# A change to a kernel

A Trainium2 kernel in Tile. Each change is traced through the code before it is run; then its result is given, and at the end why.

## The inputs

The reference program's inputs, by name, type and shape:

~~~text
L0_attn_a_x: float32 [8, 1024, 256]
L0_attn_a_delta_W: float32 [256, 256]
L0_attn_a_delta_b: float32 [256]
L0_attn_a_B_W: float32 [16, 256]
L0_attn_a_B_b: float32 [16]
L0_attn_a_C_W: float32 [16, 256]
L0_attn_a_C_b: float32 [16]
L0_attn_a_A_log: float32 [256, 16]
L0_attn_a_dt_bias: float32 [256]
L0_attn_a_tau: float32 [16]
L0_attn_a_Wi_W: float32 [16, 256]
L0_attn_a_Wi_b: float32 [16]
L0_attn_a_Wr_W: float32 [16, 16]
L0_attn_a_sel_W: float32 [256, 16]
L0_attn_a_sel_b: float32 [256]
L0_attn_a_h0: float32 [1, 16]
L0_attn_b_Wq: float32 [256, 256]
L0_attn_b_Wk: float32 [256, 256]
L0_attn_b_Wv: float32 [256, 256]
L0_attn_b_Wf: float32 [16, 256]
L0_attn_b_Wg1: float32 [16, 256]
L0_attn_b_Wg2: float32 [256, 16]
L0_attn_b_ln_w: float32 [256]
L0_attn_b_Wo: float32 [256, 256]
L0_ffn_Wr: float32 [256, 8]
L0_ffn_W1: float32 [8, 256, 1024]
L0_ffn_W2: float32 [8, 1024, 256]
~~~

## The kernel

This version passes the check below. Parts that the changes do not touch are left out, as marked.

~~~python
from contextlib import ExitStack
from itertools import chain
import concourse.bass as bass
import concourse.tile as tile
from concourse import mybir
from concourse.masks import make_identity
from concourse._compat import with_exitstack
F32 = mybir.dt.float32
F32R = mybir.dt.float32r
BF16 = mybir.dt.bfloat16
I32 = mybir.dt.int32
AF = mybir.ActivationFunctionType
ALU = mybir.AluOpType
AX = mybir.AxisListType
PSUM = bass.MemoryType.PSUM
DRAM = bass.MemoryType.DRAM
IOA = bass.IndirectOffsetOnAxis
P = 128
D = 256
L = 1024
NJ = L // P
NS = 16
# ... lines 23 to 25 left out
C_M, C_R, C_P, C_ID = 256, 257, 258, 259
EPS = 1e-5
BIG = 16384.0
def drain(gen):
    for _ in gen:
        pass
class Builder:
    def __init__(self, ctx, tc, aps, out):
        self.ctx, self.tc, self.nc = ctx, tc, tc.nc
        self.a = aps
        self.out = out
        self.x = aps["x"]
        self.NB = self.x.shape[0]
# ... lines 39 to 49 stand in the diff
        self.ident = T("ident", [P, P])
        make_identity(nc, self.ident)
        self.mhalf = T("mhalf", [P, NJ])
        nc.vector.memset(self.mhalf, -0.5)
        self.ones = T("ones", [P, P])
        nc.vector.memset(self.ones, 1.0)
        self.onesb = T("onesb", [P, P], BF16)
        nc.vector.memset(self.onesb, 1.0)
        self.trib = T("trib", [P, P], BF16)
        nc.vector.memset(self.trib, 1.0)
        nc.gpsimd.affine_select(
            self.trib, self.trib, pattern=[[1, P]], compare_op=ALU.is_ge,
            fill=0.0, base=0, channel_multiplier=-1,
# ... lines 63 to 67 left out
        nc.vector.tensor_scalar(self.tokbig, self.tokbig, BIG, None, ALU.add)
# ... lines 69 to 84 left out
        for i in range(2):
            self.disp.append(dr.tile([NE * self.CAP, RW], F32, name=f"disp{i}", tag=f"disp{i}"))
        self.x2 = dr.tile([self.NTOK, D], F32, name="x2", tag="x2")
        self.xres = dr.tile([self.NTOK, D], F32, name="xres", tag="xres")
        self.cdram = dr.tile([NB, NS, L], F32, name="cdram", tag="cdram")
# ... lines 90 to 101 left out
    def scatter(self, dst, nrows, idx, src, group):
        nc, tc = self.nc, self.tc
        s = nc.gpsimd.indirect_dma_start(
            dst, IOA(idx, 0), src, None, bounds_check=nrows - 1, oob_is_err=False
        )
        tc.declare_no_dep(s.ins, group=group, reason="each scatter writes rows of its own")
        tc.add_to_no_dep_group(group, s.ins)
    def ln_stats(self, pool, x3, tag, n=NJ):
        nc = self.nc
        st = pool.tile([P, n, 6], F32, name=f"st_{tag}", tag=f"st_{tag}")
        mv = pool.tile([P, n, 2], F32, name=f"mv_{tag}", tag=f"mv_{tag}")
        rs = pool.tile([P, n], F32, name=f"rs_{tag}", tag=f"rs_{tag}")
        nb = pool.tile([P, n], F32, name=f"nb_{tag}", tag=f"nb_{tag}")
        for j in range(n):
            nc.vector.bn_stats(st[:, j, :], x3[:, j, 0:D])
            if j % 4 == 3:
                yield
        for j in range(n):
            nc.vector.bn_aggr(mv[:, j, :], st[:, j, :])
        nc.vector.tensor_scalar(rs, mv[:, :, 1], EPS, None, ALU.add)
        nc.vector.tensor_scalar(nb, mv[:, :, 0], -1.0, None, ALU.mult)
        nc.gpsimd.tensor_tensor(rs, rs, self.mhalf[:, 0:n], ALU.pow)
        nc.gpsimd.tensor_tensor(nb, nb, rs, ALU.mult)
        yield
        return nb, rs
    def ssm_pools(self):
        tc = self.tc
        s = self.ssm_ctx = ExitStack()
        self.ssm_c = s.enter_context(tc.tile_pool(name="ssm_c", bufs=1))
        self.p1 = s.enter_context(tc.tile_pool(name="ssm_1", bufs=1))
        self.p2 = s.enter_context(tc.tile_pool(name="ssm_2", bufs=2))
        self.p3 = s.enter_context(tc.tile_pool(name="ssm_3", bufs=3))
        self.psu = s.enter_context(tc.tile_pool(name="ps_u", bufs=3, space=PSUM))
        self.psy = s.enter_context(tc.tile_pool(name="ps_y", bufs=1, space=PSUM))
        self.psm = s.enter_context(tc.tile_pool(name="ps_m", bufs=1, space=PSUM))
    def ssm_setup(self):
        nc, a = self.nc, self.a
# ... lines 139 to 163 stand in the diff
        self.mask = T("mask", [P, 2, NS])
        self.invA = T("invA", [P, 2, NS])
        nc.scalar.activation(amag, al, AF.Exp)
        nc.vector.tensor_scalar(self.negA, amag, -1.0, None, ALU.mult)
        nc.vector.tensor_scalar(self.mask, amag, 1e-6, None, ALU.is_lt)
        nc.vector.tensor_scalar(amag, amag, 1e-6, None, ALU.max)
        nc.vector.reciprocal(amag, amag)
        nc.vector.scalar_tensor_tensor(self.invA, self.mask, 1.0, amag, ALU.subtract, ALU.mult)
        self.dbias = T("dbias", [P, 2])
        nc.vector.tensor_tensor(self.dbias, db, dtb, ALU.add)
        self.diag = T("diag", [P, 2 * NS, P])
        mcnt = T("mcnt", [P, 1])
        nc.vector.tensor_reduce(mcnt, self.mask, AX.XY, ALU.add)
        mp = self.psm.tile([P, 512], F32, name="mp", tag="m")
        nc.tensor.matmul(mp[0:1, 0:1], mcnt, self.ones[:, 0:1], start=True, stop=True)
        self.mflag = T("mflag", [1, 1], I32)
        nc.vector.tensor_copy(self.mflag, mp[0:1, 0:1])
        rp = self.psm.tile([P, 512], F32, name="rp", tag="m")
        nc.tensor.matmul(rp[:NS, 0:1], wrT, self.h0, start=True, stop=True)
        self.cellb = T("cellb", [NS, 1])
        nc.vector.tensor_tensor(self.cellb, rp[:NS, 0:1], wib, ALU.add)
        nc.vector.tensor_scalar(self.cellb, self.cellb, 2.0, None, ALU.mult)
        self.rtau = T("rtau", [NS, 1])
        nc.vector.tensor_scalar(self.rtau, tau, 0.1, 10.0, ALU.max, ALU.min)
        nc.vector.reciprocal(self.rtau, self.rtau)
        nc.vector.tensor_scalar(self.rtau, self.rtau, 0.1, None, ALU.mult)
    def set_diag(self, col):
        for i in range(2 * NS):
# ... lines 192 to 229 stand in the diff
        cp = psm.tile([P, 512], F32, name=f"cp{b}", tag="m")
        for k in range(2):
            nc.tensor.matmul(cp[:NS, 0:1], self.wiT[:, k, :], gc[:, k : k + 1], start=(k == 0), stop=(k == 1))
        nh = p2.tile([NS, 1], F32, name=f"nh{b}", tag="nh")
        nc.scalar.activation(nh, cp[:NS, 0:1], AF.Exp, bias=self.cellb, scale=2.0)
        nc.vector.tensor_scalar(nh, nh, 1.0, None, ALU.add)
        nc.vector.reciprocal(nh, nh)
        nc.vector.tensor_scalar(nh, nh, -2.0, 1.0, ALU.mult, ALU.add)
        nc.vector.tensor_tensor(nh, nh, self.h0, ALU.subtract)
        nc.vector.scalar_tensor_tensor(nh, nh, self.rtau, self.h0, ALU.mult, ALU.add)
        yield
        sp = psm.tile([P, 512], F32, name=f"sp{b}", tag="m")
        for k in range(2):
            nc.tensor.matmul(sp[:, k : k + 1], self.selT[:, k * P : (k + 1) * P], nh, start=True, stop=True)
        sel = p2.tile([P, 2], F32, name=f"sel{b}", tag="sel")
        nc.vector.tensor_tensor(sel, sp[:, 0:2], self.selb, ALU.add)
        nc.scalar.activation(sel, sel, AF.Exp, scale=-1.0)
        nc.vector.tensor_scalar(sel, sel, 1.0, None, ALU.add)
        nc.vector.reciprocal(sel, sel)
        S["sel"] = sel
        yield
        dw = p1.tile([P, 2, D], F32, name=f"dw{b}", tag="dw")
        bc = p1.tile([P, 2, 2 * NS], F32, name=f"bc{b}", tag="bc")
# ... lines 253 to 288 stand in the diff
                        start=(k == 0), stop=(k == 1),
# ... lines 290 to 299 stand in the diff
            nc.gpsimd.tensor_tensor(dl[:, e, :], dl[:, e, :], l1[:, e, :], ALU.add)
            nc.scalar.activation(l1[:, e, :], w[:, e, :], AF.Identity, bias=1.0)
            yield
# ... lines 303 to 312 stand in the diff
            for g in list(bg):
                if next(g, self) is self:
                    bg.remove(g)
        def ld_c(b, n):
            cbcs[b, n] = p3.tile([P, L], F32, name=f"cbc{b}_{n}", tag="cbc", bufs=4)
            nc.sync.dma_start(cbcs[b, n], self.cdram[b, n].partition_broadcast(P))
        def mk_u(b, n, js):
            S = SS[b]
            if (b, n) not in uts:
                uts[b, n] = p2.tile([P, NJ, D], F32, name=f"ut{b}_{n}", tag="ut")
            for j in js:
                nc.scalar.activation(
                    uts[b, n][:, j, :], S["xn"][:, j, :], AF.Copy, scale=S["bt"][:, j, n : n + 1]
                )
        def mk_a(b, n, dh):
            av = avs[b, n, dh] = p3.tile([P, L], F32, name=f"a{b}_{n}_{dh}", tag="av", bufs=4)
            nc.scalar.activation(av, SS[b]["dl"][:, dh, :], AF.Exp, scale=self.negA[:, dh, n : n + 1])
        def mk_t(b, n, dh, hf):
            u = us[b, n, dh, hf] = self.psu.tile([P, 512], F32, name=f"u{b}_{n}_{dh}_{hf}", tag="u")
            for q in range(4):
                nc.tensor.transpose(
                    u[:, q * P : (q + 1) * P], uts[b, n][:, hf * 4 + q, dh * P : (dh + 1) * P], self.ident
                )
        def mk_y(b, n, dh, hf):
            if (b, dh) not in ys:
                ys[b, dh] = self.psy.tile([P, L], F32, name=f"y{b}_{dh}", tag=f"y{dh}")
            c0 = hf * 512
            nc.tensor.matmul(
                ys[b, dh][:, c0 : c0 + 512], self.diag[:, dh * NS + n, :], hvs[b, n, dh][:, c0 : c0 + 512],
                start=(n == 0), stop=(n == NS - 1),
            )
            if hf == 1:
                del hvs[b, n, dh]
                if n == NS - 1:
                    S = SS[b]
                    if dh == 0:
                        S["yT"] = p1.tile([P, 2, L], F32, name=f"yT{b}", tag="w")
                    nc.scalar.activation(
                        S["yT"][:, dh, :], ys.pop((b, dh)), AF.Copy, scale=S["sel"][:, dh : dh + 1]
                    )
                    if dh == 1:
                        bg.append(finish(b, SS.pop(b)))
        def scan_half(b, n, dh, hf):
            av, hv, u = avs[b, n, dh], hvs[b, n, dh], us.pop((b, n, dh, hf))
            c0 = hf * 512
            if masked:
                nc.vector.tensor_tensor(u, SS[b]["dl"][:, dh, c0 : c0 + 512], u, ALU.mult)
            else:
                nc.vector.scalar_tensor_tensor(u, av[:, c0 : c0 + 512], -1.0, u, ALU.add, ALU.mult)
            nc.vector.tensor_tensor_scan(
# ... lines 363 to 371 stand in the diff
        mk_t(*units[0], 1)
        LAG = 4
        NU = len(units)
        for i in range(NU + LAG):
            if i < NU:
                b, n, dh = units[i]
                if n == 0 and dh == 0:
# ... lines 379 to 385 stand in the diff
                    ld_c(b + 1, 1)
                if i + 2 - dh < NU:
                    nx = units[i + 2 - dh]
                    mk_u(nx[0], nx[1], range(4 * dh, 4 * dh + 4))
                if i + 2 < NU:
                    mk_a(*units[i + 2])
            for hf in range(2):
                if i + 1 < NU:
                    mk_t(*units[i + 1], hf)
                if i >= LAG:
                    mk_y(*units[i - LAG], hf)
            if i < NU:
                hvs[b, n, dh] = p3.tile([P, L], F32, name=f"h{b}_{n}_{dh}", tag="hv", bufs=7)
                for hf in range(2):
                    scan_half(b, n, dh, hf)
                nc.gpsimd.tensor_tensor(hvs[b, n, dh], hvs[b, n, dh], cbcs[b, n], ALU.mult)
                avs.pop((b, n, dh))
# ... lines 403 to 405 left out
    def ssm_out(self, b, S, masked, then):
        nc = self.nc
        yT = S["yT"]
        rows = self.p2.tile([P, NJ, RW], F32, name=f"rows{b}", tag="rows")
        xres = self.xres[b * L : (b + 1) * L, :].rearrange("(j p) d -> p j d", p=P)
        nc.sync.dma_start(rows[:, :, 0:D], (self.x[b] if masked else self.xres[b * L : (b + 1) * L, :]).rearrange("(j p) d -> p j d", p=P))
        for q in range(4):
            tp = self.psm.tile([P, 512], F32, name=f"yt{b}_{q}", tag="m")
            for i in range(2):
                for dh in range(2):
                    j = 2 * q + i
                    nc.tensor.transpose(
                        tp[:, i * D + dh * P : i * D + (dh + 1) * P], yT[:, dh, j * P : (j + 1) * P], self.ident
                    )
            nc.vector.tensor_tensor(
                rows[:, 2 * q : 2 * q + 2, 0:D], tp.rearrange("p (i d) -> p i d", d=D),
                rows[:, 2 * q : 2 * q + 2, 0:D], ALU.add,
            )
            yield
        if masked:
            nc.sync.dma_start(xres, rows[:, :, 0:D])
        elif self.stop == "x1":
            nc.sync.dma_start(self.out[b * L : (b + 1) * L, :].rearrange("(j p) d -> p j d", p=P), rows[:, :, 0:D])
        if not masked:
            yield from self.router(b, rows, 0, self.x2, self.p2, self.psm, "m")
    def router(self, b, rows, i, dst, pool, psm, tag):
        nc = self.nc
        NT = NJ
        disp, base = self.disp[i], self.bases[i]
        nb, rs = yield from self.ln_stats(pool, rows, "r")
        eng = nc.vector if b == self.NB - 1 else nc.gpsimd
        lgs = pool.tile([P, NT, NE], F32, name=f"lgs{i}_{b}", tag="r_lgs")
        for qt in range(4):
            j0 = 2 * qt
            t = pool.tile([P, 2, D], F32, name=f"t{i}_{b}_{qt}", tag="rt", bufs=1)
            for q in range(2):
                j = j0 + q
                eng.tensor_scalar(
                    t[:, q, :], rows[:, j, 0:D], rs[:, j : j + 1], nb[:, j : j + 1], ALU.mult, ALU.add
                )
            yield
            tT = pool.tile([P, 2, 256], F32, name=f"tT{i}_{b}_{qt}", tag="rt2", bufs=1)
            tp = psm.tile([P, 512], F32, name=f"rtp{i}_{b}_{qt}", tag=tag)
            for k in range(2):
                for q in range(2):
                    nc.tensor.transpose(
                        tp[:, k * 256 + q * P : k * 256 + (q + 1) * P], t[:, q, k * P : (k + 1) * P], self.ident
                    )
            nc.scalar.copy(tT.rearrange("p k t -> p (k t)"), tp)
            eng.tensor_tensor(t, t, rows[:, j0 : j0 + 2, 0:D], ALU.add)
            nc.sync.dma_start(
                dst[b * L + j0 * P : b * L + (j0 + 2) * P, :].rearrange("(j p) d -> p j d", p=P), t
            )
            yield
            lg = psm.tile([P, 512], F32, name=f"lg{i}_{b}_{qt}", tag=tag)
# ... lines 461 to 466 left out
            nc.vector.tensor_copy(
                lgs[:, j0 : j0 + 2, :].rearrange("p j e -> p (j e)"), lg[:, 0 : 2 * NE]
            )
            yield
        def S(name, shape, dt=F32):
            return pool.tile(shape, dt, name=f"{name}{i}_{b}", tag=f"r_{name}")
        def bc(ap):
# ... lines 474 to 479 left out
        nc.vector.tensor_tensor(ex, lgs, bc(mx), ALU.subtract)
# ... lines 481 to 483 left out
        nc.vector.tensor_reduce(se, ex, AX.X, ALU.add)
# ... lines 485 to 487 left out
        nc.vector.tensor_tensor(sc, sc, bj(self.rank), ALU.mult)
        nc.vector.tensor_reduce(mx, sc, AX.X, ALU.max)
        oh = S("oh", [P, NT, NE])
        nc.vector.tensor_tensor(oh, sc, bc(mx), ALU.is_equal)
# ... lines 492 to 495 left out
        for j in range(NT):
            nc.vector.tensor_tensor(ohc[:, j + 1, :], ohc[:, j, :], ohb[:, j, :], ALU.add)
        yield
        pp = psm.tile([P, 512], F32, name=f"pp{i}_{b}", tag=tag)
# ... lines 500 to 504 left out
        nc.vector.tensor_tensor(pos, pp[:, 0:W].rearrange("p (j e) -> p j e", e=NE), bj(base), ALU.add)
        nc.vector.tensor_tensor(base, base, pp[:, W : W + NE], ALU.add)
        kp = S("kp", [P, NT, NE])
        nc.vector.tensor_tensor(kp, pos, bj(self.elim), ALU.is_lt)
        nc.vector.tensor_tensor(kp, kp, oh, ALU.mult)
        nc.vector.tensor_tensor(pos, pos, oh, ALU.mult)
        kept = S("kept", [P, NT])
        flat = S("flat", [P, NT])
        nc.vector.tensor_reduce(kept, kp, AX.X, ALU.add)
        nc.vector.tensor_reduce(flat, pos, AX.X, ALU.add)
        tb = self.tokbig[:, b * NT : (b + 1) * NT]
        nc.vector.tensor_tensor(flat, flat, tb, ALU.subtract)
        nc.vector.tensor_tensor(flat, flat, kept, ALU.mult)
        nc.vector.tensor_tensor(flat, flat, tb, ALU.add)
        ix = S("ix", [P, NT], I32)
        nc.vector.tensor_copy(ix, flat)
        nc.vector.tensor_copy(rows[:, :, C_M], nb)
        nc.vector.tensor_copy(rows[:, :, C_R], rs)
        nc.vector.tensor_copy(rows[:, :, C_ID].bitcast(I32), self.tok[:, b * NT : (b + 1) * NT])
        yield
        for j in range(NT):
            self.scatter(disp[:, :], NE * self.CAP, ix[:, j : j + 1], rows[:, j, :], f"disp{i}")
            if j % 2:
# ... lines 528 to 556 stand in the diff
        s = self.gla_ctx = ExitStack()
        cp = s.enter_context(tc.tile_pool(name="gla_c", bufs=1))
        self.g1 = s.enter_context(tc.tile_pool(name="gla_1", bufs=1))
        self.g2 = s.enter_context(tc.tile_pool(name="gla_2", bufs=2))
        self.pa = s.enter_context(tc.tile_pool(name="ps_a", bufs=2, space=PSUM))
        self.pc = s.enter_context(tc.tile_pool(name="ps_c", bufs=1, space=PSUM))
        def T(name, shape, dt=F32):
            return cp.tile(shape, dt, name=name, tag=name)
        def split(name, src, shape):
            hi, lo = T(name + "h", shape, F32R), T(name + "l", shape, F32R)
            nc.scalar.copy(hi, src)
            nc.vector.tensor_tensor(lo, src, hi.bitcast(F32), ALU.subtract)
            return hi, lo
        scr = self.g2.tile([P, NJ, RW], F32, name="scr", tag="gx", bufs=2).rearrange("p j c -> p (j c)")
# ... lines 571 to 575 left out
        raw = self.g2.tile([P, NJ, RW], F32, name="wqkvr", tag="gx", bufs=2)
# ... lines 577 to 596 left out
        nc.vector.tensor_scalar(raw, raw, 0.5, None, ALU.mult)
# ... lines 598 to 623 left out
        nc.vector.tensor_tensor(
            self.wg2[32:48, :], wg2r[32:48, :], wg2h[32:48, :].bitcast(F32), ALU.subtract
# ... lines 626 to 635 left out
        for i in range(2):
            nc.vector.tensor_reduce(self.par[:, i : i + 1], bd[:, i::2, 0], AX.X, ALU.add)
# ... lines 638 to 673 left out
        self.fdram = self.dr.tile([self.NB, 2, 64 * 3 * P], BF16, name="fdram", tag="fdram")
        self.adram = self.dr.tile([self.NB, 2, 64 * 3 * P], BF16, name="adram", tag="adram")
# ... lines 676 to 679 left out
        for k in range(2):
            nc.vector.tensor_scalar(wor[:, k, :], wor[:, k, :], lw[:, k : k + 1], None, ALU.mult)
# ... lines 682 to 687 left out
        nc.vector.tensor_tensor(
            self.wo, wor, cm[:, 0:D].unsqueeze(1).to_broadcast([P, 2, D]), ALU.subtract
# ... lines 690 to 700 left out
    def gla_load(self, b, S):
        xt = S["xt"] = self.g2.tile([P, NJ, RW], F32, name=f"gx{b}", tag="gx", bufs=2)
        self.nc.sync.dma_start(
            xt[:, :, 0:D], self.x2[b * L : (b + 1) * L, :].rearrange("(j p) d -> p j d", p=P)
        )
    def gla_pre(self, b, hf):
        t = self.gts[b, hf] = self.g1.tile([P, 4, D], F32, name=f"gt{b}_{hf}", tag="gt")
        r0 = b * L + hf * 512
        self.nc.sync.dma_start(t, self.x2[r0 : r0 + 512, :].rearrange("(j p) d -> p j d", p=P))
    def gla_prep(self, b, hf, S):
# ... lines 711 to 714 left out
        nb, rs = yield from self.ln_stats(g1, t, "g", 4)
        for q in range(4):
            nc.gpsimd.tensor_scalar(
                t[:, q, :], t[:, q, :], rs[:, q : q + 1], nb[:, q : q + 1], ALU.mult, ALU.add
# ... lines 719 to 721 left out
        for _ in range(self.lagp):
# ... lines 723 to 726 left out
        for k in range(2):
            tp = pa.tile([P, 512], F32, name=f"gtp{b}_{k}_{hf}", tag="a")
            for q in range(4):
                nc.tensor.transpose(tp[:, q * P : (q + 1) * P], t[:, q, k * P : (k + 1) * P], self.ident)
            nc.scalar.copy(th[:, k, :], tp)
            nc.vector.tensor_tensor(tl[:, k, :], tp, th[:, k, :].bitcast(F32), ALU.subtract)
            yield
        if (b, hf) != (self.NB - 1, 1):
# ... lines 735 to 746 left out
        nc.vector.tensor_tensor(g1T[64:80, :], fp[64:80, :], gh[64:80, :].bitcast(F32), ALU.subtract)
        yield
        yield
        zp = pa.tile([P, 512], F32, name=f"gz{b}_{hf}", tag="a")
        for q in range(4):
            nc.tensor.transpose(
                zp[:, q * 16 : (q + 1) * 16], fT[96:112, q * P : (q + 1) * P], self.ident[96:112, 96:112]
# ... lines 754 to 756 left out
        nc.vector.tensor_scalar(f, zp[:, 0:64], 0.0, None, ALU.min)
        nc.scalar.activation(w, zp[:, 0:64], AF.Abs)
        nc.scalar.activation(w, w, AF.Exp, scale=-1.0)
        H["f"], H["w"] = f, w
        yield
    def gla_cum(self, b, hf, H):
# ... lines 763 to 765 left out
        l1 = g1.tile([P, 64], F32, name=f"fl{b}_{hf}", tag="fl")
        nc.scalar.activation(l1, w, AF.Ln, bias=1.0)
        nc.vector.tensor_tensor(f, f, l1, ALU.subtract)
        nc.vector.tensor_scalar(l1, w, 1.0, -1.0, ALU.add, ALU.add)
        nc.vector.tensor_tensor(w, w, l1, ALU.subtract)
        nc.vector.tensor_tensor(f, f, w, ALU.subtract)
# ... lines 772 to 776 left out
    def silu(self, z, parts):
# ... lines 778 to 780 left out
        for out, r, cols in parts:
            nc.vector.scalar_tensor_tensor(out, th[r, cols], 1.0, z[r, cols], ALU.add, ALU.mult)
    def gla_proj(self, b, hf, S):
# ... lines 784 to 831 left out
        for pr in range(2):
            tp = pa.tile([P, 512], F32, name=f"kTp{b}_{hf}_{pr}", tag="a")
# ... lines 834 to 901 left out
    def phase_gla(self):
# ... lines 903 to 906 left out
        NB = self.NB
        SS = {0: {}}
        drain(self.gla_prep(0, 0, SS[0]))
        next(setup)
        self.gla_st(0, SS[0])
        drain(self.gla_proj(0, 0, SS[0]))
        units = [(b, hf, i) for b in range(NB) for hf in range(2) for i in range(8)]
        NU = len(units)
        Ws, Ps, sbs, kvs, ovs, its, ogs, prs = {}, {}, {}, {}, {}, {}, {}, {}
# ... lines 916 to 964 left out
            pt = Ps[n] = g2.tile([P, 512], F32, name=f"P{n}", tag="P")
# ... lines 966 to 975 left out
        def mk_sb(n):
            st = SS[units[n][0]]["st"]
            sb = sbs[n] = g2.tile([P, 2, P], F32, name=f"sb{n}", tag="sb", bufs=3)
            nc.vector.tensor_tensor(
                sb, st, self.bdmask.rearrange("p h v -> p (h v)").unsqueeze(1).to_broadcast([P, 2, P]), ALU.mult
            )
        def upd(n):
            b, hf, i = units[n]
            S = SS[b]
            st = S["st"]
            for blk in range(2):
                nc.vector.scalar_tensor_tensor(
                    st[:, blk], st[:, blk], S[hf]["dec"][:, blk, i : i + 1], kvs[n // 2][:, blk, i % 2, :],
                    ALU.mult, ALU.add,
# ... lines 990 to 992 left out
        def mk_i(n):
            b, hf, i = units[n]
# ... lines 995 to 998 left out
            for blk in range(2):
                nc.tensor.matmul(
                    its[n // 2][:, blk, c, :], sb[:, blk], SS[b][hf]["qt"][:, blk, i * 64 : (i + 1) * 64],
                    start=True, stop=True,
                )
        def mk_o(n):
            b, hf, i = units[n]
            H, q, c = SS[b][hf], i // 2, i % 2
# ... lines 1007 to 1019 left out
            it = g2.tile([P, 2, 2, 64], F32, name=f"is{n}", tag="is", bufs=1)
# ... lines 1021 to 1025 left out
            nc.vector.tensor_tensor(o, o, it, ALU.add)
            og = ogs[n // 2] = g2.tile([P, 2, P], F32, name=f"og{n}", tag="og", bufs=4)
            nc.vector.scalar_tensor_tensor(
                og, H["gate"][:, :, q * P : (q + 1) * P], 1.0, o.rearrange("p k c t -> p k (c t)"), ALU.add, ALU.mult
            )
        def mk_st(m):
# ... lines 1032 to 1037 left out
            st6, mv, rs = prs[m // 2]
            og = ogs[m]
            tp = pa.tile([P, 512], F32, name=f"otp{m}", tag="a")
            for k in range(2):
                nc.tensor.transpose(tp[:, k * P : (k + 1) * P], og[:, k, :], self.ident)
            nc.vector.bn_stats(st6[:, m % 2, :], tp[:, 0:D])
            if m % 2:
                for q in range(2):
                    nc.vector.bn_aggr(mv[:, q, :], st6[:, q, :])
                nc.vector.tensor_scalar(rs, mv[:, :, 1], 4.0 * EPS, None, ALU.add)
                nc.gpsimd.tensor_tensor(rs, rs, self.mhalf[:, 0:2], ALU.pow)
        def mk_w(m):
            b, j = m // NJ, m % NJ
            rs = prs[m // 2][2]
# ... lines 1052 to 1055 left out
            xt = SS[b]["xt"]
            nc.vector.scalar_tensor_tensor(
                xt[:, j, 0:D], yp[:, 0:D], rs[:, m % 2 : m % 2 + 1], xt[:, j, 0:D], ALU.mult, ALU.add
            )
            if j == NJ - 1:
                if self.stop == "x3":
                    nc.sync.dma_start(
                        self.out[b * L : (b + 1) * L, :].rearrange("(j p) d -> p j d", p=P), xt[:, :, 0:D]
                    )
                todo.append((b, xt))
        def chain_b(b):
            yield from self.gla_prep(b, 1, SS[b])
            yield from self.gla_proj(b, 1, SS[b])
            if b + 1 < NB:
                SS[b + 1] = {}
                yield from self.gla_prep(b + 1, 0, SS[b + 1])
                self.gla_st(b + 1, SS[b + 1])
                while cur[0] < 16 * b + 8:
                    yield
                yield from self.gla_proj(b + 1, 0, SS[b + 1])
        next(setup)
        self.gla_load(0, SS[0])
# ... lines 1078 to 1085 left out
        for n in range(NU + 4):
            if n < NU:
                b, hf, i = units[n]
                cur[0] = n
                if hf == 0 and i == 0:
                    if b:
                        self.gla_load(b, SS[b])
# ... lines 1093 to 1121 left out
        if self.stop != "x3":
            drain(self.router(b, xt, 1, self.out, self.g1, pa, "a"))
# ... lines 1124 to 1129 left out
    def phase_moe(self, i, dst):
        nc, tc, a = self.nc, self.tc, self.a
        with ExitStack() as s:
            wp = s.enter_context(tc.tile_pool(name=f"moe_w{i}", bufs=2))
            p2 = s.enter_context(tc.tile_pool(name=f"moe_2{i}", bufs=2))
            pst = s.enter_context(tc.tile_pool(name=f"moe_pt{i}", bufs=2, space=PSUM))
            ps1 = s.enter_context(tc.tile_pool(name=f"moe_p1{i}", bufs=3, space=PSUM))
            ps2 = s.enter_context(tc.tile_pool(name=f"moe_p2{i}", bufs=3, space=PSUM))
# ... lines 1138 to 1144 left out
            def weights(e):
                W = {}
                for nm, src, shp in (
                    ("w1", a["W1"][e].rearrange("(k p) f -> p k f", p=P), [P, 2, DFF]),
                    ("w2", a["W2"][e].rearrange("(c p) d -> p c d", p=P), [P, 8, D]),
                ):
                    raw = wp.tile(shp, F32, name=f"{nm}raw{i}_{e}", tag=f"{nm}raw")
                    nc.sync.dma_start(raw, src)
# ... lines 1153 to 1155 left out
                    nc.gpsimd.tensor_tensor(lo, raw, hi.bitcast(F32), ALU.subtract)
                    W[nm] = (hi, lo)
                return W
            def slots(e, g0, ng):
                r0 = e * self.CAP + g0 * P
                rows = p2.tile([P, 4, RW], F32, name=f"sl{i}_{e}_{g0}", tag="sl", bufs=3)
# ... lines 1162 to 1164 left out
                t = p2.tile([P, 4, D], F32, name=f"st{i}_{e}_{g0}", tag="st")
                for q in range(ng):
                    nc.gpsimd.tensor_scalar(
                        t[:, q, :], rows[:, q, 0:D], rows[:, q, C_R : C_R + 1], rows[:, q, C_M : C_M + 1],
                        ALU.mult, ALU.add,
                    )
                N = ng * P
                xh = p2.tile([P, 2, 512], F32R, name=f"xh{i}_{e}_{g0}", tag="xh")
                xl = p2.tile([P, 2, 512], F32R, name=f"xl{i}_{e}_{g0}", tag="xl")
                for k in range(2):
                    tp = pst.tile([P, 512], F32, name=f"mt{i}_{e}_{g0}_{k}", tag="mt")
                    for q in range(ng):
                        nc.tensor.transpose(tp[:, q * P : (q + 1) * P], t[:, q, k * P : (k + 1) * P], self.ident)
                    nc.scalar.copy(xh[:, k, 0:N], tp[:, 0:N])
                    nc.vector.tensor_tensor(xl[:, k, 0:N], tp[:, 0:N], xh[:, k, 0:N].bitcast(F32), ALU.subtract)
                return rows, xh, xl
            def up(e, g0, ng, W, X):
                N = ng * P
                rows, xh, xl = X
                hh = p2.tile([P, 8, 512], F32R, name=f"hh{i}_{e}_{g0}", tag="hh")
                hl = p2.tile([P, 8, 512], F32R, name=f"hl{i}_{e}_{g0}", tag="hl")
                wh, wl = W["w1"]
                for f in range(8):
# ... lines 1188 to 1196 left out
                    nc.scalar.activation(hh[:, f, 0:N], pt[:, 0:N], AF.Relu)
                    nc.vector.scalar_tensor_tensor(
                        hl[:, f, 0:N], pt[:, 0:N], 0.0, hh[:, f, 0:N].bitcast(F32), ALU.max, ALU.subtract
                    )
                return hh, hl
            def down(e, g0, ng, W, X, H):
# ... lines 1203 to 1205 left out
                res = p2.tile([P, 4, D], F32, name=f"res{i}_{e}_{g0}", tag="res")
                for q in range(ng):
# ... lines 1208 to 1215 left out
                    nc.vector.scalar_tensor_tensor(
                        res[:, q, :], pt, rows[:, q, C_P : C_P + 1], rows[:, q, 0:D], ALU.mult, ALU.add
                    )
                    self.scatter(
                        dst, self.NTOK, rows[:, q, C_ID : C_ID + 1].bitcast(I32), res[:, q, :], f"comb{i}"
                    )
            work = [(e, g0, ng) for e in range(NE) for g0, ng in groups]
            W = {0: weights(0)}
            X = slots(*work[0])
            for n, (e, g0, ng) in enumerate(work):
                H = up(e, g0, ng, W[e], X)
                if g0 == 0 and e + 1 < NE:
                    W[e + 1] = weights(e + 1)
                Xn = slots(*work[n + 1]) if n + 1 < len(work) else None
                down(e, g0, ng, W[e], X, H)
                X = Xn
@with_exitstack
# ... lines 1233 to 1239 stand in the diff
    if stop == "x2":
        K.phase_moe(0, K.x2[:, :])
        tc.nc.sync.dma_start(out, K.x2[:, :])
        return
    K.phase_moe(0, K.x2[:, :])
    K.phase_gla()
    if stop == "x3":
        return
    K.phase_moe(1, out)
def layout(inputs):
    import numpy as np
    def A(n):
        return np.asarray(inputs[n])
    r = {
        "x": A("L0_attn_a_x"),
        "A_log": A("L0_attn_a_A_log"),
        "WiT": A("L0_attn_a_Wi_W").T,
        "selT": A("L0_attn_a_sel_W").T,
        "dWT": A("L0_attn_a_delta_W").T,
        "BCWT": np.concatenate([A("L0_attn_a_B_W").T, A("L0_attn_a_C_W").T], axis=1),
        "WrecT": A("L0_attn_a_Wr_W").T,
        "sel_b": A("L0_attn_a_sel_b"),
        "delta_b": A("L0_attn_a_delta_b"),
        "dt_bias": A("L0_attn_a_dt_bias"),
        "B_b": A("L0_attn_a_B_b"),
        "C_b": A("L0_attn_a_C_b"),
        "Wi_b": A("L0_attn_a_Wi_b"),
        "tau": A("L0_attn_a_tau"),
        "h0": A("L0_attn_a_h0"),
# ... lines 1269 to 1279 left out
def kernel(**inputs):
    import numpy as np
    import concourse.bacc as bacc
    from concourse.bass_utils import run_bass_kernel_spmd
    arrays = {f"in_{k}": v for k, v in layout(inputs).items()}
    nc = bacc.Bacc("TRN2", target_bir_lowering=False, num_devices=1)
    aps = {
        k[3:]: nc.dram_tensor(k, v.shape, mybir.dt.from_np(v.dtype), kind="ExternalInput").ap()
        for k, v in arrays.items()
    }
    nb = arrays["in_x"].shape[0]
    out = nc.dram_tensor("out", [nb * L, D], F32, kind="ExternalOutput").ap()
# ... lines 1292 to 1294 left out
    return np.asarray(r.results[0]["out"]).reshape(nb, L, D)
~~~

## The check

Each version is built for the chip and then run in the instruction-level simulator with its race detector on. The run must end, and the outputs must be finite and agree with the reference within bounds. A version can fail by a data race, a semaphore race, a deadlock, NaN or inf, wrong values, a read of memory that it has not written, or a refusal by the build. The simulator fills memory that was never written with NaN and refuses most reads of bytes that still belong to an earlier tile. Tile gives a tile its slot at its first write; tiles of one tag take their slots in the order in which the code first writes them, while other ready work may be reordered; a deadlock over slots is found when the kernel is built. The race detector takes semaphore waits and drains, with what follows from them, as order. Queue order serves between TensorE's matmuls and transposes, except in the row-tile case below; on another engine it does not order a compute instruction's write after an earlier compute instruction's read, whatever the distance. It also counts as data races, when nothing orders them, two engines on one PSUM bank and 32-partition quadrant, reads included; two matmuls from different row tiles of one tiling mode into one bank and quadrant; and two Pool instructions in which different Q7 cores both read or both write the same 16 partitions, the cores being counted from each operand's start partition. A wait on an engine's compute instruction covers its earlier compute instructions. Most reads of SBUF or PSUM bytes last written under another tensor's name are refused, padding included.

## Change 1, to the kernel above

~~~diff
--- before.py
+++ after.py
@@ -39,11 +39,13 @@
         self.NTOK = self.NB * L
         self.CAP = int(1.25 * self.NTOK / NE)
         assert self.CAP % P == 0
+    def pools(self):
+        tc, ctx = self.tc, self.ctx
+        self.c = ctx.enter_context(tc.tile_pool(name="const", bufs=1))
+        self.dr = ctx.enter_context(tc.tile_pool(name="dram", bufs=1, space=DRAM))
     def setup(self):
-        nc, tc, ctx, a = self.nc, self.tc, self.ctx, self.a
-        NB = self.NB
-        c = self.c = ctx.enter_context(tc.tile_pool(name="const", bufs=1))
-        dr = self.dr = ctx.enter_context(tc.tile_pool(name="dram", bufs=1, space=DRAM))
+        nc, a = self.nc, self.a
+        NB, c, dr = self.NB, self.c, self.dr
         def T(name, shape, dt=F32):
             return c.tile(shape, dt, name=name, tag=name)
         self.T = T
@@ -139,25 +141,25 @@
         cp = self.ssm_c
         def T(name, shape, dt=F32):
             return cp.tile(shape, dt, name=name, tag=name)
-        def load(name, ap, shape):
+        def load(name, ap, shape, eng=nc.sync):
             t = T(name, shape)
-            nc.sync.dma_start(t, ap)
+            eng.dma_start(t, ap)
             return t
-        al = load("al", a["A_log"].rearrange("(k p) n -> p k n", p=P), [P, 2, NS])
+        al = load("al", a["A_log"].rearrange("(k p) n -> p k n", p=P), [P, 2, NS], nc.scalar)
+        wrT = load("wrT", a["WrecT"], [NS, NS], nc.scalar)
+        self.h0 = load("h0", a["h0"].rearrange("o n -> n o"), [NS, 1], nc.scalar)
+        wib = load("wib", a["Wi_b"].rearrange("(n o) -> n o", o=1), [NS, 1])
+        tau = load("tau", a["tau"].rearrange("(n o) -> n o", o=1), [NS, 1])
         self.wiT = load("wiT", a["WiT"].rearrange("(k p) n -> p k n", p=P), [P, 2, NS])
-        self.selT = load("selT", a["selT"], [NS, D])
+        self.selT = load("selT", a["selT"], [NS, D], nc.scalar)
+        selb = load("selb", a["sel_b"].rearrange("(k p) -> p k", p=P), [P, 2], nc.scalar)
         self.dwT = load("dwT", a["dWT"].rearrange("(k p) e -> p k e", p=P), [P, 2, D])
-        self.bcT = load("bcT", a["BCWT"].rearrange("(k p) n -> p k n", p=P), [P, 2, 2 * NS])
-        wrT = load("wrT", a["WrecT"], [NS, NS])
-        selb = load("selb", a["sel_b"].rearrange("(k p) -> p k", p=P), [P, 2])
         db = load("db", a["delta_b"].rearrange("(k p) -> p k", p=P), [P, 2])
         dtb = load("dtb", a["dt_bias"].rearrange("(k p) -> p k", p=P), [P, 2])
+        self.bcT = load("bcT", a["BCWT"].rearrange("(k p) n -> p k n", p=P), [P, 2, 2 * NS], nc.scalar)
         self.bcb = T("bcb", [2 * NS, 1])
-        nc.sync.dma_start(self.bcb[0:NS, :], a["B_b"].rearrange("(n o) -> n o", o=1))
-        nc.sync.dma_start(self.bcb[NS : 2 * NS, :], a["C_b"].rearrange("(n o) -> n o", o=1))
-        wib = load("wib", a["Wi_b"].rearrange("(n o) -> n o", o=1), [NS, 1])
-        tau = load("tau", a["tau"].rearrange("(n o) -> n o", o=1), [NS, 1])
-        self.h0 = load("h0", a["h0"].rearrange("o n -> n o"), [NS, 1])
+        nc.scalar.dma_start(self.bcb[0:NS, :], a["B_b"].rearrange("(n o) -> n o", o=1))
+        nc.scalar.dma_start(self.bcb[NS : 2 * NS, :], a["C_b"].rearrange("(n o) -> n o", o=1))
         self.selb = selb
         amag = T("amag", [P, 2, NS])
         self.negA = T("negA", [P, 2, NS])
@@ -192,38 +194,42 @@
             self.nc.vector.tensor_scalar(
                 self.diag[:, i, :], self.ident, col[:, i // NS, i % NS : i % NS + 1], None, ALU.mult
             )
-    def load_x(self, b, S):
+    def load_x(self, b, S, alone=False):
         xn = S["xn"] = self.p2.tile([P, NJ, D], F32, name=f"xn{b}", tag="xn")
         src = self.x[b].rearrange("(j p) d -> p j d", p=P)
         for h in range(2):
-            self.nc.sync.dma_start(xn[:, 4 * h : 4 * h + 4, :], src[:, 4 * h : 4 * h + 4, :])
+            eng = self.nc.scalar if alone and h else self.nc.sync
+            eng.dma_start(xn[:, 4 * h : 4 * h + 4, :], src[:, 4 * h : 4 * h + 4, :])
     def prelude(self, b, S, alone=False):
         nc = self.nc
         p1, p2, psm = self.p1, self.p2, self.psm
         if "xn" not in S:
             self.load_x(b, S)
         xn = S["xn"]
-        nb, rs = yield from self.ln_stats(p2, xn, "a")
-        eng = nc.vector if alone else nc.gpsimd
-        for j in range(NJ):
-            eng.tensor_scalar(
-                xn[:, j, :], xn[:, j, :], rs[:, j : j + 1], nb[:, j : j + 1], ALU.mult, ALU.add
-            )
-            if j % 2:
-                yield
         xnT = p1.tile([P, 2, L], F32, name=f"xnT{b}", tag="xnT")
         ga = p2.tile([P, 2, 2], F32, name=f"ga{b}", tag="ga")
-        for k in range(2):
-            for hf in range(2):
-                tp = psm.tile([P, 512], F32, name=f"tp{b}_{k}_{hf}", tag="m")
-                for q in range(4):
-                    nc.tensor.transpose(
-                        tp[:, q * P : (q + 1) * P], xn[:, hf * 4 + q, k * P : (k + 1) * P], self.ident
+        for j0, nj in ((0, 4), (4, 4)) if alone else ((0, NJ),):
+            nb, rs = yield from self.ln_stats(p2, xn[:, j0 : j0 + nj, :], "r" if j0 else "a", nj)
+            for j in range(nj):
+                xj, rj, nj_ = xn[:, j0 + j, :], rs[:, j : j + 1], nb[:, j : j + 1]
+                if alone and j == 1:
+                    nc.scalar.activation(xj, xj, AF.Identity, bias=nj_, scale=rj)
+                else:
+                    eng = nc.vector if alone and j != 3 else nc.gpsimd
+                    eng.tensor_scalar(xj, xj, rj, nj_, ALU.mult, ALU.add)
+                if j % 2:
+                    yield
+            for hf in range(j0 // 4, (j0 + nj) // 4):
+                for k in range(2):
+                    tp = psm.tile([P, 512], F32, name=f"tp{b}_{k}_{hf}", tag="m")
+                    for q in range(4):
+                        nc.tensor.transpose(
+                            tp[:, q * P : (q + 1) * P], xn[:, hf * 4 + q, k * P : (k + 1) * P], self.ident
+                        )
+                    nc.scalar.activation(
+                        xnT[:, k, hf * 512 : (hf + 1) * 512], tp, AF.Copy, accum_out=ga[:, k, hf : hf + 1]
                     )
-                nc.scalar.activation(
-                    xnT[:, k, hf * 512 : (hf + 1) * 512], tp, AF.Copy, accum_out=ga[:, k, hf : hf + 1]
-                )
-                yield
+                    yield
         gc = p2.tile([P, 2], F32, name=f"gc{b}", tag="gc")
         nc.vector.tensor_tensor(gc, ga[:, :, 0], ga[:, :, 1], ALU.add)
         nc.vector.tensor_scalar(gc, gc, 1.0 / L, None, ALU.mult)
@@ -253,36 +259,38 @@
         for k in range(2):
             nc.vector.tensor_scalar(dw[:, k, :], self.dwT[:, k, :], sel[:, k : k + 1], None, ALU.mult)
             nc.vector.tensor_scalar(bc[:, k, :], self.bcT[:, k, :], sel[:, k : k + 1], None, ALU.mult)
-        cT = p1.tile([2 * NS, L], F32, name=f"cT{b}", tag="cT")
-        for hf in range(2):
-            cps = psm.tile([P, 512], F32, name=f"cps{b}_{hf}", tag="m")
-            for k in range(2):
-                nc.tensor.matmul(
-                    cps[: 2 * NS, :], bc[:, k, :], xnT[:, k, hf * 512 : (hf + 1) * 512],
-                    start=(k == 0), stop=(k == 1),
-                )
-            nc.scalar.activation(
-                cT[:, hf * 512 : (hf + 1) * 512], cps[: 2 * NS, :], AF.Identity, bias=self.bcb
-            )
-            yield
-        nc.sync.dma_start(self.cdram[b], cT[NS:, :])
-        bp = psm.tile([P, 512], F32, name=f"bp{b}", tag="m")
-        for j in range(NJ):
-            nc.tensor.transpose(
-                bp[:, j * NS : (j + 1) * NS], cT[0:NS, j * P : (j + 1) * P], self.ident[0:NS, 0:NS]
-            )
-        bt = p2.tile([P, NJ, NS], F32, name=f"bt{b}", tag="bt")
-        nc.vector.tensor_copy(bt, bp[:, 0 : NJ * NS].rearrange("p (j n) -> p j n", n=NS))
-        S["bt"] = bt
-        yield
         dl = p2.tile([P, 2, L], F32, name=f"dl{b}", tag="dl")
         S["dl"] = dl
         w = p1.tile([P, 2, L], F32, name=f"w{b}", tag="w")
         l1 = p1.tile([P, 2, L], F32, name=f"l1{b}", tag="l1")
-        for e in range(2):
+        def bc_rows():
+            cT = p1.tile([2 * NS, L], F32, name=f"cT{b}", tag="cT")
+            for hf in range(2):
+                cps = psm.tile([P, 512], F32, name=f"cps{b}_{hf}", tag="m")
+                for k in range(2):
+                    nc.tensor.matmul(
+                        cps[: 2 * NS, :], bc[:, k, :], xnT[:, k, hf * 512 : (hf + 1) * 512],
+                        start=(k == 0), stop=(k == 1),
+                    )
+                nc.scalar.activation(
+                    cT[:, hf * 512 : (hf + 1) * 512], cps[: 2 * NS, :], AF.Identity, bias=self.bcb
+                )
+                yield
+            nc.sync.dma_start(self.cdram[b], cT[NS:, :])
+            bp = psm.tile([P, 512], F32, name=f"bp{b}", tag="m")
+            for j in range(NJ):
+                nc.tensor.transpose(
+                    bp[:, j * NS : (j + 1) * NS], cT[0:NS, j * P : (j + 1) * P], self.ident[0:NS, 0:NS]
+                )
+            bt = p2.tile([P, NJ, NS], F32, name=f"bt{b}", tag="bt")
+            nc.vector.tensor_copy(bt, bp[:, 0 : NJ * NS].rearrange("p (j n) -> p j n", n=NS))
+            S["bt"] = bt
+            yield
+        def z_rows(e):
             db = self.dbias[:, e : e + 1]
             for hf in range(2):
-                zp = psm.tile([P, 512], F32, name=f"zp{b}_{e}_{hf}", tag="m")
+                pool, tag = (self.psu, "u") if alone else (psm, "m")
+                zp = pool.tile([P, 512], F32, name=f"zp{b}_{e}_{hf}", tag=tag)
                 for k in range(2):
                     nc.tensor.matmul(
                         zp, dw[:, k, e * P : (e + 1) * P], xnT[:, k, hf * 512 : (hf + 1) * 512],
@@ -290,10 +298,28 @@
                     )
                 cols = slice(hf * 512, (hf + 1) * 512)
                 nc.scalar.activation(w[:, e, cols], zp, AF.Abs, bias=db)
-                nc.scalar.activation(dl[:, e, cols], zp, AF.Relu, bias=db)
+                if alone:
+                    nc.vector.tensor_scalar(dl[:, e, cols], zp, db, 0.0, ALU.add, ALU.max)
+                else:
+                    nc.scalar.activation(dl[:, e, cols], zp, AF.Relu, bias=db)
                 yield
             nc.scalar.activation(w[:, e, :], w[:, e, :], AF.Exp, scale=-1.0)
             yield
+        if alone:
+            yield from z_rows(0)
+            yield from bc_rows()
+            yield from z_rows(1)
+            for e in range(2):
+                nc.scalar.activation(l1[:, e, :], w[:, e, :], AF.Ln, bias=1.0)
+                c = self.p3.tile([P, L], F32, name=f"c{b}_{e}", tag="hv", bufs=7)
+                nc.vector.tensor_scalar(c, w[:, e, :], 1.0, None, ALU.add)
+                nc.vector.scalar_tensor_tensor(c, c, 1.0, w[:, e, :], ALU.subtract, ALU.subtract)
+                nc.vector.tensor_tensor(dl[:, e, :], dl[:, e, :], l1[:, e, :], ALU.add)
+                nc.vector.tensor_tensor(dl[:, e, :], dl[:, e, :], c, ALU.subtract)
+            return
+        yield from bc_rows()
+        for e in range(2):
+            yield from z_rows(e)
         nc.scalar.activation(l1, w, AF.Ln, bias=1.0)
         yield
         for e in range(2):
@@ -303,10 +329,11 @@
             nc.vector.scalar_tensor_tensor(w[:, e, :], l1[:, e, :], 1.0, w[:, e, :], ALU.subtract, ALU.subtract)
             nc.gpsimd.tensor_tensor(dl[:, e, :], dl[:, e, :], w[:, e, :], ALU.subtract)
             yield
-    def ssm_run(self, masked, spawn, finish, SS):
+    def ssm_run(self, masked, batches, spawn, finish, SS):
         nc = self.nc
         p1, p2, p3 = self.p1, self.p2, self.p3
-        units = [(b, n, dh) for b in range(self.NB) for n in range(NS) for dh in range(2)]
+        units = [(b, n, dh) for b in batches for n in range(NS) for dh in range(2)]
+        b0, b1 = batches[0], batches[-1]
         bg = []
         cbcs, uts, avs, us, hvs, ys = {}, {}, {}, {}, {}, {}
         def tick():
@@ -363,9 +390,9 @@
                 hv[:, c0 : c0 + 512], av[:, c0 : c0 + 512], u,
                 0.0 if hf == 0 else hv[:, 511:512], ALU.mult, ALU.add,
             )
-        ld_c(0, 0)
-        ld_c(0, 1)
-        mk_u(0, 0, range(NJ))
+        ld_c(b0, 0)
+        ld_c(b0, 1)
+        mk_u(b0, 0, range(NJ))
         mk_a(*units[0])
         mk_a(*units[1])
         mk_t(*units[0], 0)
@@ -379,7 +406,7 @@
                     spawn(b, bg, SS)
                 if dh == 0 and n + 2 < NS:
                     ld_c(b, n + 2)
-                if dh == 0 and n == NS - 1 and b + 1 < self.NB:
+                if dh == 0 and n == NS - 1 and b < b1:
                     while bg:
                         tick()
                     ld_c(b + 1, 0)
@@ -528,29 +555,30 @@
                 yield
     def phase_ssm(self):
         nc, tc = self.nc, self.tc
-        self.ssm_pools()
-        self.ssm_setup()
         flag = nc.values_load(self.mflag[0:1, 0:1], min_val=0, max_val=D * NS)
-        def run(masked, SS):
+        def run(masked, batches, SS):
             def spawn(b, bg, SS):
-                if b == 0 and not masked:
+                if masked:
+                    return
+                if b == 0:
                     bg.append(self.init_all())
                 if b + 1 < self.NB:
                     SS[b + 1] = {}
                     bg.append(self.prelude(b + 1, SS[b + 1]))
-            self.ssm_run(masked, spawn, lambda b, S: self.ssm_out(b, S, masked, None), SS)
+            self.ssm_run(masked, batches, spawn, lambda b, S: self.ssm_out(b, S, masked, None), SS)
+        drain(self.prelude(0, self.S0, alone=True))
+        self.set_diag(self.invA)
         with tc.If(flag > 0) as cond:
             self.set_diag(self.mask)
-            SS = {0: {}}
-            drain(self.prelude(0, SS[0]))
-            run(True, SS)
+            for b in range(self.NB):
+                S = {}
+                drain(self.prelude(b, S))
+                run(True, [b], {b: S})
+            self.set_diag(self.invA)
         with cond.Else():
             for b in range(self.NB):
                 nc.scalar.dma_start(self.xres[b * L : (b + 1) * L, :], self.x[b])
-        S0 = {}
-        drain(self.prelude(0, S0, alone=True))
-        self.set_diag(self.invA)
-        run(False, {0: S0})
+        run(False, list(range(self.NB)), {0: self.S0})
         self.ssm_ctx.close()
     def gla_setup(self):
         nc, tc, a = self.nc, self.tc, self.a
@@ -1233,7 +1261,12 @@
 def hybrid_block(ctx, tc, aps, out, stop=None):
     K = Builder(ctx, tc, aps, out)
     K.stop = stop
+    K.pools()
+    K.ssm_pools()
+    K.S0 = {}
+    K.load_x(0, K.S0, alone=True)
     K.setup()
+    K.ssm_setup()
     K.phase_ssm()
     if stop == "x1":
         return
~~~

### Trace

1. Hunks in order.
- `pools()` is split from `setup`; it opens `const` and `dram`.
- `ssm_setup`: loads are reordered, some move to the `nc.scalar` queue; shapes unchanged.
- `load_x`/`prelude`: with `alone`, the second half of `xn` loads on `nc.scalar`; statistics run in two halves with tags "a" and "r" in `p2`; normalisation is spread over three engines; transposes use `psm` tag "m".
- `bc_rows`/`z_rows`: with `alone`, `zp` comes from `psu` tag "u", Relu moves to VectorE, scratch `c` uses `p3` tag "hv".
- `ssm_run` takes `batches`; `b0`, `b1` replace 0 and `NB`.
- `phase_ssm`: `prelude(0, self.S0, alone=True)` and `set_diag(self.invA)` move ahead of `tc.If`; the masked branch runs batch by batch.
- `hybrid_block`: `pools`, `ssm_pools`, `load_x`, `setup`, `ssm_setup`, `phase_ssm`.

2. Pool order. `const` and `dram` open on `ctx`, then the `ssm_*` pools on `ssm_ctx`, which `self.ssm_ctx.close()` closes first. The nesting stays last in, first out. `load_x` needs `p2` and `self.x`, both set before the call. `ssm_setup` needs `self.ones` and `psm`; `K.setup()` and `K.ssm_pools()` precede it.

3. Queues. The moved loads are float32 to float32, no cast, no transpose; the Trainium skill's page "DMA: Bandwidth & Descriptors" allows plain copies from both SP and ACT. Each destination is a pool tile whose readers Tile orders after the load. The two halves of `xn0`, rows 0:4 and 4:8, are disjoint.

4. Split statistics. Trip (0, 4): `ln_stats` on `xn[:, 0:4]`, tag "a", `st` is [128, 4, 6]. Trip (4, 4): tag "r", shared with the router's [128, 8, 6] tiles in the same `p2`; slots are sized to the larger. `mhalf[:, 0:4]` fits its 8 columns. Normalisation: j = 0 and 2 on VectorE, j = 1 on ScalarE as `rj * x + nj_`, j = 3 on GpSimd; all compute `x * rs + nb`. `nj_` is a separate name and leaves `nj` intact. `hf` runs `range(0, 1)` then `range(1, 2)`, so all four `ga[:, k, hf]` are written before `gc` reads them. These `nb`, `rs` tiles have their last read inside the prelude.

5. `z_rows` with `alone`. Four `zp` tiles, [128, 512] float32, one bank each, rotate through 3 "u" slots; the fourth needs one of the first three released, and their readers do not depend on the fourth. Do ScalarE's `AF.Abs` and VectorE's `tensor_scalar` collide on `zp`? The Trainium skill's page "PSUM — Partial Sum Buffer" says two engines reading one bank and quadrant collide. Both read one Tile tile, and Tile serialises same-bank pairs of two engines within a tensor, which orders them. The VectorE instruction has one PSUM tensor input plus a pointer scalar: legal. `max(zp + db, 0)` equals the Relu.

6. Tail with `alone`: `c = w + 1`, then `(c - 1) - w`, then `dl += l1`, `dl -= c`. The other path forms `1 + w` in `l1` and the same difference in `w`. Values agree. Two `c` tiles take 2 of 7 "hv" slots, same shape [128, 1024], freed at once.

7. `ssm_run` with `[b]`: `b0 = b1 = b`, 32 units; `b < b1` is false, so no prefetch of `b + 1`. With the full list, `b1 = NB - 1` gives the former condition. The final drain of `bg` in 403 to 405 is left out.

8. What crosses the `If`? The early prelude leaves in `S0`:
- `xn0`: `p2` tag "xn", read by `mk_u` in `run(False, ...)`.
- `bt0`: tag "bt", read by `mk_u`.
- `dl0`: tag "dl", read by `mk_a`.
- `sel0`: tag "sel", read in `mk_y` at n = 15.
`ssm_2` has `bufs=2`. Each of the four tags therefore holds one slot, written before the `If` and last read after it. One slot per tag is left for the masked branch. In the earlier version the branch came first and had both slots, which allowed `prelude(b + 1)` in the background; the change removes that with `if masked: return`.

9. Does the branch need two live tiles of these tags? b = 0: `S = {}`, `load_x` writes a new `xn0` into the free slot; `run(True, [0], ...)` reads it up to `mk_u(0, 15, ...)`. b = 1: `load_x` writes `xn1` and needs that slot back. Its release depends on the `mk_u` reads of batch 0, which depend on nothing in batch 1. `dl`: the last read is `scan_half(0, 15, 1, 1)`, before `prelude(1)` in code. `bt`: last read in `mk_u`. `sel`: last read in `mk_y(0, 15, 1, 1)` in the `LAG` trips i = 32 to 35, still inside `run`. Last b: the same, and the slot is free after the branch for `prelude(1)` of the unmasked run. One slot suffices on every trip, so no cycle forms from these lines.

10. Single-slot tags of `p1`. `xnT`, `dw`, `bc`, `cT`, `w`, `l1` of the early prelude all have their last read inside it, so none is held over the `If`. In the branch, `yT{b}` shares tag "w" with `w{b+1}`: `w{b+1}` waits for `ssm_out(b)`'s transposes. Those sit in `bg`; `mk_y` appends `finish` at i = 35, the last trip, so the drain must lie in the omitted 403 to 405, which the last batch of any run needs equally. Tag "m" has one slot; `ssm_out(b)` tiles precede `prelude(b + 1)` tiles in code, and none waits on a later one.

11. `cdram[0]`. The early prelude writes it; the masked `prelude(0)` writes it again from the same `x`, weights and `sel`, so the unmasked `ld_c(0, n)` reads an equivalent value on either branch. `cdram` is a DRAM pool tile, so its writes and reads are tracked. `cdram[b]` for b above 0 is written by `prelude(b)` before `ld_c(b, 0)`, behind `while bg: tick()`.

12. `diag`. Outside: `invA`. Taken branch: `mask`, then `invA` again at its end. Else branch: untouched, still `invA`. The unmasked `mk_y` reads `invA` on both routes. `xres` is written by masked `ssm_out` or by the Else copies for every b. `mflag` is written in `ssm_setup`, before `values_load`.

13. Space. No tag is new: "r", "u" and "hv" exist with equal or larger shapes; PSUM stays 3 + 2×2 + 1 = 8 banks. `ssm_c` is now opened earlier but was live alongside `const` before.

14. Weighing. No printed line gives a certain fault. The riskiest new access is the set `xn0`, `bt0`, `dl0`, `sel0` held across `tc.If` while the branch allocates the same tags; `if masked: return` with `run(True, [b], {b: S})` keeps the branch to one slot. Next is the two-engine read of `zp`, ordered within one tile. A slot deadlock at build time is the likeliest failure if one occurs. The forecast is a pass.

Verdict before the run: it passes the check (chance of passing: 70 in 100).

### Result

The version deadlocked.

~~~text
DeadlockException: Deadlock detected!
Tile ohc0_2_12606 (needed by I-12607, InstMemset from kernel.py::522) is waiting for a slot of tag 'r_ohc' of pool 'ssm_2' (bufs=2); all of that tag's slots are held by ohc0_0_10286, ohc0_1_11446.
Tile xn0_429 (needed by I-396, BassTileConditionalBlock from kernel.py::571) is waiting for a slot of tag 'xn' of pool 'ssm_2' (bufs=2); only 1 of that tag's slots is held (by xn0_81), but this control-flow block can't start until as many are free as its body uses.
If the tiles on a line above must be live at the same time, raise bufs= for their tag or give some of them another tag.
  line 1325, in kernel: with tile.TileContext(nc) as tc:
~~~

## Trying a fix

The second line of the message is the fault: xn0_81, written by the early load_x and read by mk_u after tc.If, holds one of the two "xn" slots. The block I-396 cannot start until as many slots are free as its body uses. The body creates a new "xn" tile per batch and, with NB at least 3, uses both slots; only one is free. The ohc0_2 line likely follows from this: ohc0_0 and ohc0_1 got their memsets early and wait for readers behind the block. Moving prelude(0, self.S0, alone=True) ahead of the If set it off. The body can be held to one slot each of "xn", "bt", "dl" and "sel", whose early tiles all live past it. One tile per tag, rewritten by each masked batch, supplies that without more SBUF.

~~~diff
--- before.py
+++ after.py
@@ -195,6 +195,11 @@
                 self.diag[:, i, :], self.ident, col[:, i // NS, i % NS : i % NS + 1], None, ALU.mult
             )
+    def held(self, b, S, tag, shape):
+        H = S.get("held", {})
+        if tag not in H:
+            H[tag] = self.p2.tile(shape, F32, name=f"{tag}{b}", tag=tag)
+        return H[tag]
     def load_x(self, b, S, alone=False):
-        xn = S["xn"] = self.p2.tile([P, NJ, D], F32, name=f"xn{b}", tag="xn")
+        xn = S["xn"] = self.held(b, S, "xn", [P, NJ, D])
         src = self.x[b].rearrange("(j p) d -> p j d", p=P)
         for h in range(2):
@@ -248,5 +253,5 @@
         for k in range(2):
             nc.tensor.matmul(sp[:, k : k + 1], self.selT[:, k * P : (k + 1) * P], nh, start=True, stop=True)
-        sel = p2.tile([P, 2], F32, name=f"sel{b}", tag="sel")
+        sel = self.held(b, S, "sel", [P, 2])
         nc.vector.tensor_tensor(sel, sp[:, 0:2], self.selb, ALU.add)
         nc.scalar.activation(sel, sel, AF.Exp, scale=-1.0)
@@ -260,5 +265,5 @@
             nc.vector.tensor_scalar(dw[:, k, :], self.dwT[:, k, :], sel[:, k : k + 1], None, ALU.mult)
             nc.vector.tensor_scalar(bc[:, k, :], self.bcT[:, k, :], sel[:, k : k + 1], None, ALU.mult)
-        dl = p2.tile([P, 2, L], F32, name=f"dl{b}", tag="dl")
+        dl = self.held(b, S, "dl", [P, 2, L])
         S["dl"] = dl
         w = p1.tile([P, 2, L], F32, name=f"w{b}", tag="w")
@@ -283,5 +288,5 @@
                     bp[:, j * NS : (j + 1) * NS], cT[0:NS, j * P : (j + 1) * P], self.ident[0:NS, 0:NS]
                 )
-            bt = p2.tile([P, NJ, NS], F32, name=f"bt{b}", tag="bt")
+            bt = self.held(b, S, "bt", [P, NJ, NS])
             nc.vector.tensor_copy(bt, bp[:, 0 : NJ * NS].rearrange("p (j n) -> p j n", n=NS))
             S["bt"] = bt
@@ -571,6 +576,7 @@
         with tc.If(flag > 0) as cond:
             self.set_diag(self.mask)
+            held = {}
             for b in range(self.NB):
-                S = {}
+                S = {"held": held}
                 drain(self.prelude(b, S))
                 run(True, [b], {b: S})
~~~

Each of the four tags now has one tile in the branch, so the block needs one slot beside the early tile, and two exist. Unmasked batches still get new tiles, since their dictionaries hold no "held" entry. No space is added. Rewriting one tile over the batches relies on Tile ordering each write after the previous batch's reads, which follow program order. The risk left is a further tag held across the block, or a second fault that this deadlock hid. Chance of passing: 78 in 100.

The patched version passed the check.

The run confirms that the deadlock is gone once the masked batches share one tile per tag; the patched version was not run on a chip. The patch cures the fault for the check. The hunks for "sel", "dl" and "bt" were not tested alone. "Moving prelude(0, self.S0, alone=True) ahead of the If set it off" is too narrow: the early `load_x` alone already holds `xn0_81`. The branch gives up fresh tiles per batch.

## Why change 1 failed

The rule comes from the message: a control-flow block whose body uses only new tiles of a tag starts only when as many of that tag's slots are free as its body uses, whatever the body's own tiles could reuse one after another. Before change 1 both `load_x` for the unmasked batch 0 and `prelude(0, S0, alone=True)` stood after the `If`, so no tile of these tags was held at its entry.

On a chip. The build stops while the instructions are being ordered, so no program exists and nothing reaches a chip.

The trace in hindsight. Step 8 listed the right four tiles and counted correctly: one slot of two held per tag. Step 9 went wrong: "One slot suffices on every trip, so no cycle forms from these lines." It traced the branch as straight-line code, with a slot taken at each first write and reused after release, and assumed without checking that a `tc.If` body draws slots in that way.

The printed code showed the exposure: `load_x` and the prelude moved above `tc.If`, and `S = {}` inside `for b in range(self.NB)` allocating new tiles of the held tags. It did not show how many free slots the builder asks for before a `tc.If` body starts.

Step 14 inherits the error: `run(True, [b], {b: S})` "keeps the branch to one slot" holds for liveness only, not for what the block demands. It named this access as the riskiest and a slot deadlock as the likeliest failure, yet forecast a pass.

To carry over. When a change leaves a pool tile live across `tc.If`, check whether the branch allocates tiles of the same tag: by the build's message the block starts only when as many slots are free as its body uses, so serial reuse inside the branch does not show that one free slot is enough.
